# A change to a kernel

A Trainium2 kernel in raw Bass. Each change is traced through the code before it is run; then its result is given, and at the end why.

## The kernel

This version passes the check below. Parts that the changes do not touch are left out, as marked.

~~~python
import math
from contextlib import ExitStack
import concourse.bass as bass
from concourse import mybir
F32 = mybir.dt.float32
I32 = mybir.dt.int32
BF16 = mybir.dt.bfloat16
F16 = mybir.dt.float16
ALU = mybir.AluOpType
ACT = mybir.ActivationFunctionType
AX_X = mybir.AxisListType.X
P = 128
N = 3125
D = 256
# ... lines 15 to 18 left out
NPAD = NT * P
RUN = 3
GE = 2 * RUN
W = P // 2
EF = -(-E // P)
# ... lines 24 to 27 left out
HEAD_JOBS = 2 * HEAD_RUNS
HEAD = HEAD_JOBS * RUN
FIRST = HEAD + ((EF - HEAD) // RUN) // 2 * RUN
FIRST_RUNS = (FIRST - HEAD) // RUN
EG = -(-(EF - HEAD) // GE)
# ... lines 33 to 36 left out
LOW = 64
HIGH = NPAD // LOW
RING = 3
AHEAD = 2
# ... lines 41 to 48 left out
HB = 18
C0 = 768
CH0 = C0 // P
# ... lines 52 to 67 left out
    def __init__(self, eng, sem, base=0):
        self.eng, self.sem, self.base, self.n = eng, sem, base, 0
# ... lines 70 to 80 left out
    def sb(self, name, shape, dt=F32):
        return self.ctx.enter_context(self.nc.sbuf_tensor(f"{self.tag}_{name}", shape, dt))
    def ps(self, name, shape, dt=F32):
        return self.ctx.enter_context(self.nc.psum_tensor(f"{self.tag}_{name}", shape, dt))
    def sem(self, name):
        if not self.sems:
            self.ctx.callback(self.release)
        self.sems.append(self.nc.alloc_semaphore(f"{self.tag}_{name}"))
        return self.sems[-1]
# ... lines 90 to 108 left out
        self.before = m.sb("before", [P, P])
# ... lines 110 to 137 left out
def clear_unused(eng, const, rows, cleared):
    for k in range(2):
        eng.dma_start(rows[k * NPAD + N:(k + 1) * NPAD, :], const.zero[0:NPAD - N, 0:D]).then_inc(cleared, 16)
# ... lines 141 to 146 left out
class Edges:
    def __init__(self, nc, ctx, x, X, x_loaded, fills, unused, unused_cleared):
# ... lines 149 to 154 left out
        self.step = m.sb("step", [P, EG])
        self.node = m.sb("node", [P, W])
        self.apart = m.sb("apart", [P, P])
        self.row_at = m.sb("row_at", [1, 2 * EG], I32)
        self.head_at = m.sb("head_at", [1, HEAD_RUNS], I32)
        self.low, self.joint = m.sb("low", [P, HEAD], BF16), m.sb("joint", [P, HEAD])
        self.good, self.minus_good = m.sb("good", [P, 1]), m.sb("minus_good", [P, 1])
        self.strays = m.sb("strays", [1, 1], I32)
    def prepare(self, nc, const, src, dst, weight, ready_rows, table, mean, scale, share, edge_sums, later, room):
        with ExitStack() as inner:
            self.build(nc, Memory(nc, inner, "edgelist"), inner, const, src, dst, weight, ready_rows, table, mean, scale,
                       share, edge_sums, later, room)
    def build(self, nc, m, ctx, const, src, dst, weight, ready_rows, table, mean, scale, share, edge_sums, later, room):
        dst_i = m.sb("dst_i", [P, ET], I32)
        rises, linked = m.sb("rises", [P, 2 * EG]), m.sb("linked", [P, 2])
        head_i, widths, head_f = m.sb("head_i", [P, HEAD], I32), m.sb("widths", [P, HEAD_RUNS]), m.sb("head_f", [P, HEAD_RUNS])
        inside = m.sb("inside", [P, HEAD_RUNS])
        first = m.sb("first", [P, P])
        base_all = m.sb("base", [P, HEAD_JOBS + 2 * EG])
        head_base, base = base_all[:, 0:HEAD_JOBS:2], base_all[:, HEAD_JOBS:]
        fits, pads, row_f = m.sb("fits", [P, ET]), m.sb("pads", [P, ET]), m.sb("row_f", [P, 2 * EG])
        count, more, rising_too, on_link, in_head = (m.sb(n, [P, 1]) for n in ("count", "more", "rising_too", "on_link", "in_head"))
        good = self.good
# ... lines 178 to 184 stand in the diff
        p_base, p_total, p_degree, p_digit = (m.ps(n, [P, 512]) for n in ("p_base", "p_total", "p_degree", "p_digit"))
        loaded, made, chain = m.sem("loaded"), m.sem("made"), m.sem("chain")
        floated, based, counted, totalled = m.sem("floated"), m.sem("based"), m.sem("counted"), m.sem("totalled")
# ... lines 188 to 202 left out
        def _(sp):
# ... lines 204 to 207 left out
            to, of, landed = later
            sp.dma_start(to, of).then_inc(landed, 16)
# ... lines 210 to 223 left out
        def _(pool):
            pool.iota(self.node[:, :], pattern=[[1, W]], base=0, channel_multiplier=0,
                      allow_small_or_imprecise_dtypes=True).then_inc(made, 1)
            pool.iota(self.apart[:, :], pattern=[[-2 * NPAD, 2], [-1, W]], base=0, channel_multiplier=1,
                      allow_small_or_imprecise_dtypes=True).then_inc(made, 1)
            pool.iota(digit[:, :], pattern=[[1, LOW], [0, HB]], base=0, channel_multiplier=0,
# ... lines 230 to 232 left out
            for r, n in enumerate(HEAD_SPANS):
# ... lines 234 to 237 left out
        def _(dve):
# ... lines 239 to 245 left out
            c.did(dve.tensor_scalar(low_i[:, :], self.src[:, :], LOW - 1, None, ALU.bitwise_and))
# ... lines 247 to 250 left out
            for t in range(2):
                c.did(dve.tensor_copy(chosen[:, t * 3 * LOW + LOW:t * 3 * LOW + 2 * LOW],
                                      const.ident[:, :].rearrange("p (n t) -> p n t", t=2)[:, :, t]))
            dve.memset(blank[:, :], 0.0).then_inc(hot, 1)
            def one_hot(i, k):
                for of, to, w in ((low, is_low[k], LOW), (high, is_high[k], HIGH)):
                    dve.tensor_tensor(to[:, :].rearrange("p (n t) -> p n t", t=HB),
                                      digit[:, 0:w * HB].rearrange("p (n t) -> p n t", t=HB),
                                      at(of, i * HB, HB).unsqueeze(1).to_broadcast([P, w, HB]), ALU.is_equal).then_inc(hot, 1)
# ... lines 260 to 263 left out
            for j in range(2, ET // HB):
# ... lines 265 to 279 left out
            dve.wait_ge(summed, ET // HB)
            dve.tensor_copy(by_digit[:, :], p_digit[:, 0:2 * HIGH]).then_inc(split, 1)
# ... lines 282 to 430 left out
def sum_strays(nc, tag, edges, table, sums, cleared, width, weighted, edge_rows=None):
    with ExitStack() as ctx:
# ... lines 433 to 436 left out
        message, onehot = m.sb("message", [P, width]), m.sb("onehot", [P, P])
        partial = m.ps("partial", [P, 512])
        ready, indexed, gathered, featured, marked, used, added, taken, asked, stored, fitting, begun = (
            m.sem(n) for n in ("ready", "indexed", "gathered", "featured", "marked", "used", "added", "taken", "asked",
# ... lines 441 to 445 left out
        def _(pool):
            with pool.If(strays(pool) <= 0):
                pool.sem_inc(fitting, 1)
            with pool.Else():
# ... lines 450 to 452 left out
                with pool.Fori(0, ET) as t:
                    pool.wait_ge(indexed, t + 1)
                    pool.sem_inc(asked, 1)
                    pool.indirect_dma_start(out=message[:, 0:D], out_offset=None, in_=table,
                                            in_offset=bass.IndirectOffsetOnAxis(ap=index[:, 0:1], axis=0)).then_inc(gathered, 16)
        @block.scalar
        def _(act):
            with act.If(strays(act) <= 0):
                act.sem_inc(fitting, 1)
            with act.Else():
                with act.Fori(0, ET) as t:
                    act.wait_ge(taken, t + 1)
                    act.copy(index[:, 0:1], edges.src[:, bass.ds(t, 1)]).then_inc(indexed, 1)
# ... lines 466 to 482 left out
        def _(dve):
            with dve.If(strays(dve) <= 0):
                dve.sem_inc(fitting, 1)
            with dve.Else():
# ... lines 487 to 489 left out
                with dve.Fori(0, ET) as t:
                    with dve.Fori(0, NT) as w:
# ... lines 492 to 494 left out
                        if weighted:
                            dve.tensor_scalar(onehot[:, :], col, edges.dst[:, bass.ds(t, 1)], edges.weight[:, bass.ds(t, 1)],
                                              ALU.is_equal, ALU.mult).then_inc(marked, 1)
                        else:
                            dve.tensor_scalar(onehot[:, :], col, edges.dst[:, bass.ds(t, 1)], None, ALU.is_equal)\
# ... lines 500 to 505 left out
        def _(pe):
            with pe.If(strays(pe) <= 0):
                pe.sem_inc(fitting, 1)
            with pe.Else():
# ... lines 510 to 512 left out
                with pe.Fori(0, ET) as t:
                    pe.wait_ge(gathered, (t + 1) * 16)
# ... lines 515 to 517 left out
                    with pe.Fori(0, NT) as w:
# ... lines 519 to 521 left out
                        pe.matmul(partial[:, 0:width], onehot[:, :], message[:, :], start=True, stop=True).then_inc(used, 1)
                    pe.wait_ge(used, (t + 1) * NT + 1)
                    pe.sem_inc(taken, 1)
class EdgeSums:
    def __init__(self, nc, ctx, tag, edges, table, sums, cleared, width, weighted, edge_rows=None, onehot=None, ring=RING):
        m = Memory(nc, ctx, tag)
        self.ring = ring
        self.edges, self.table, self.sums, self.cleared = edges, table, sums, cleared
        self.width, self.weighted, self.edge_rows = width, weighted, edge_rows
        self.message = m.sb("message", [P, self.ring * GE * width])
# ... lines 532 to 538 stand in the diff
    def tiles(self, g):
        first = range(RUN) if g < FIRST_RUNS else ()
        return [*first, *(RUN + k for k in range(RUN) if FIRST + g * RUN + k < EF)]
    def rows(self, g):
        return slice(0 if g < FIRST_RUNS else W, P)
    def place(self, g):
        return HEAD + g * GE
    def slot(self, buf, g, size):
        k = g % self.ring
        return buf[:, k * GE * size:(k + 1) * GE * size]
    def slot_shift(self, g):
# ... lines 550 to 565 stand in the diff
    def features(self, sp, g):
        if g >= self.ring:
            sp.wait_ge(self.used, g - self.ring + 1)
        sp.dma_start(self.slot(self.message, g, self.width).rearrange("p (k a) -> p k a", a=self.width)[:, :, D:D + DE],
                     self.edge_rows[self.place(g) * P:(self.place(g) + GE) * P, :].rearrange("(k p) d -> p k d", p=P))\
            .then_inc(self.featured[g % self.ring], 16)
    def store(self, sp, g):
# ... lines 573 to 579 left out
        for h, at_row in zip(halves, row_at):
            sp.dma_start(self.sums[bass.ds(at_row, W), :], self.held(g)[h * W:(h + 1) * W, :]).then_inc(self.stored, 16)
# ... lines 582 to 584 left out
    def mark(self, dve, g):
        if g >= self.ring:
            dve.wait_ge(self.used, g - self.ring + 1)
        e, hot = self.edges, self.slot(self.onehot, g, W)
        if self.weighted:
            for k in self.tiles(g):
                t = self.place(g) + k
                ins = dve.tensor_scalar(hot[:, k * W:(k + 1) * W], e.node[:, 0:W], e.rel[:, t:t + 1], e.weight[:, t:t + 1],
                                        ALU.is_equal, ALU.mult)
            ins.then_inc(self.marked, 1)
        else:
            dve.tensor_tensor(hot.rearrange("p (k n) -> p k n", n=W), e.node[:, 0:W].unsqueeze(1).to_broadcast([P, GE, W]),
                              e.rel[:, self.place(g):self.place(g) + GE].unsqueeze(2).to_broadcast([P, GE, W]), ALU.is_equal)\
# ... lines 598 to 601 left out
    def products(self, pe, g):
        pe.wait_ge(self.marked, g + 1)
        tiles = self.tiles(g)
        pe.wait_ge(self.gathered[g % self.ring], (g // self.ring * GE + len(tiles)) * 16)
        if self.edge_rows is not None:
            pe.wait_ge(self.featured[g % self.ring], (g // self.ring + 1) * 16)
# ... lines 608 to 613 left out
        msg, hot = self.slot(self.message, g, w), self.slot(self.onehot, g, W)
        for k in sorted(tiles, key=lambda k: k % RUN):
            h = k // RUN
            mm = pe.matmul(self.partial[h * W:(h + 1) * W, 0:w], hot[:, k * W:(k + 1) * W], msg[:, k * w:(k + 1) * w],
# ... lines 618 to 622 left out
    def move(self, act, g):
# ... lines 624 to 627 left out
        act.copy(self.held(g)[of, :], self.partial[of, 0:self.width]).then_inc(self.moved, 1)
    def feed(self, sp, groups):
        for g in groups:
            if self.edge_rows is not None:
                for f in range(self.ring) if g == 0 else (g + self.ring - 1,):
                    if f < EG:
                        self.features(sp, f)
            self.store(sp, g)
    def finish(self, sp):
        sp.wait_ge(self.stored, EG * 32 - 16)
class Head:
    def __init__(self, nc, ctx, tag, edges, counts, digits, low, joint, room=None, features=None):
        m = Memory(nc, ctx, tag)
        self.edges, self.weighted, self.features_of = edges, room is not None, features
        self.counts, self.low, self.joint = counts, low, joint
        self.low_iota, self.joint_iota = digits[:, 0:3 * P].bitcast(BF16), digits[:, 3 * P:3 * P + JOINT // 2].bitcast(F16)
        if self.weighted:
            a, b = RUN * 3 * P // 2, RUN * 3 * P // 2 + 3 * HEAD
            self.pieces = [room[:, 0:a].bitcast(BF16), m.sb("pieces", [P, RUN * 3 * P], BF16)]
            self.weights, self.rest, self.piece = room[:, a:b], room[:, b:b + 2 * HEAD], room[:, b + 2 * HEAD:b + 2 * HEAD + HEAD // 2].bitcast(BF16)
# ... lines 648 to 653 left out
        self.landed = [m.sem(f"landed{k}") for k in range(2)]
# ... lines 655 to 659 left out
    def clear(self, act, const):
        act.copy(self.counts.rearrange("p (h n) -> p h n", n=P), const.zero[:, 0:P].unsqueeze(1).to_broadcast([P, NT, P]))\
            .then_inc(self.cleared, 1)
        if self.features_of is not None:
            act.copy(self.features_of[1][:, :], const.zero[0:DE + 1, 0:P]).then_inc(self.cleared, 1)
# ... lines 665 to 682 left out
    def features(self, sp, r):
# ... lines 684 to 687 left out
        sp.dma_start(self.rows[r % 2][:, :].rearrange("p (k a) -> p k a", a=DE + 1)[:, :, 0:DE],
                     self.features_of[0][r * GE * P:(r + 1) * GE * P, :].rearrange("(k p) d -> p k d", p=P))\
            .then_inc(self.landed[r % 2], 16)
# ... lines 691 to 717 left out
    def weigh(self, act, j):
# ... lines 719 to 721 left out
        for k in range(RUN):
            for p in range(3):
                w, s = p * HEAD + j * RUN + k, (k * 3 + p) * P
                ins = act.activation(self.pieces[j % 2][:, s:s + P], self.low_of(j, k), ACT.Copy, scale=self.weights[:, w:w + 1])
        ins.then_inc(self.weighed, 1)
    def products(self, pe, j):
# ... lines 728 to 741 left out
        if self.features_of is not None and j % 2:
            r, a = j // 2, DE + 1
            span = HEAD_SPANS[r]
            pe.wait_ge(self.landed[r % 2], (r // 2 + 1) * 16)
            for k in range(GE):
                mm = pe.matmul(self.sum[0:a, self.width(j):self.width(j) + span], self.rows[r % 2][:, k * a:(k + 1) * a],
                               self.places[r % 2][:, k * span:(k + 1) * span], start=(k == 0), stop=(k == GE - 1))
# ... lines 749 to 758 left out
        to = self.counts.rearrange("p (h n) -> p h n", n=P)[:, :, bass.ds(at_node, span)]
# ... lines 760 to 786 left out
def spread(groups, parts):
    n = len(groups)
    return [groups[n * k // parts:n * (k + 1) // parts] for k in range(parts)]
def qkv_channels(nc, const, X, mean, scale, share, weight, loaded, YT, stats, edge_sums, groups, counts, digits, low, joint, edge_features, counted):
    with ExitStack() as ctx:
# ... lines 792 to 797 left out
        head = Head(nc, ctx, "head0", edge_sums.edges, counts, digits, low, joint, None,
                    (edge_sums.edge_rows, edge_features))
        block = ctx.enter_context(nc.Block(no_gpsimd_drain=True))
        beside = spread(groups, CH0 * NG)
# ... lines 802 to 808 stand in the diff
            for r in range(2):
                head.features(sp, r)
            for q in range(CH0 * NG):
# ... lines 812 to 815 left out
        def _(dve):
# ... lines 817 to 823 left out
            def measure(g, q):
                dve.wait_ge(stored, g * CH0 + q + 1)
                for h in range(2):
                    s, y = (q * NG + g) * 12 + h * 6, q * NPAD + g * GN + h * GH
                    dve.bn_stats(stats[:, s:s + 6], YT[:, y:y + GH])
# ... lines 829 to 835 left out
            for g in range(NG):
                if g + 1 < NG:
                    stage(g + 1)
                for q in range(CH0):
                    measure(g, q)
                    head.on_vector(dve, g * CH0 + q)
                    for e in beside[g * CH0 + q]:
# ... lines 843 to 847 left out
        def _(pe):
            pe.wait_ge(loaded, 16)
            for g in range(NG):
# ... lines 851 to 859 left out
                for q in range(CH0):
                    if g * CH0 + q > 1:
                        pe.wait_ge(stored, g * CH0 + q - 1)
# ... lines 863 to 868 left out
                    head.on_tensor(pe, g * CH0 + q)
                    for e in beside[g * CH0 + q]:
                        edge_sums.products(pe, e)
        @block.scalar
        def _(act):
            head.clear(act, const)
            for g in range(NG):
                if g:
                    act.wait_ge(made, g * CH0)
                for t in range(GT):
                    act.wait_ge(turning, g * GT + t + 1)
                    act.copy(turned[:, :].rearrange("p (c n) -> p c n", c=2)[:, :, t * P:(t + 1) * P],
                             p_turn[:, (t % 2) * 512:(t % 2) * 512 + D].rearrange("p (c n) -> p c n", c=2)).then_inc(kept, 1)
                for q in range(CH0):
                    act.wait_ge(made, g * CH0 + q + 1)
                    y = q * NPAD + g * GN
                    act.copy(YT[:, y:y + GN].rearrange("p (h n) -> p h n", h=2),
                             p_out[q % 2][:, :].rearrange("p (h n) -> p h n", h=2)[:, :, 0:GH]).then_inc(stored, 1)
                    for e in beside[g * CH0 + q]:
                        edge_sums.move(act, e)
def mixer(nc, const, YT, stats, gamma, beta, FT, sumsq, w_dw, w_pw, w_res, b_res, edge_sums, groups, load_more, X, row_mean, counts, counted, edge_features, head_rows):
    with ExitStack() as ctx:
        m = Memory(nc, ctx, "mix")
        gamma_c, beta_c = m.sb("gamma_c", [P, CH0]), m.sb("beta_c", [P, CH0])
        pair = m.sb("pair", [P, 2 * CH0])
        mean, var, root, tmp, bn_scale, bn_shift = (m.sb(n, [P, CH0]) for n in ("mean", "var", "root", "tmp", "bn_scale", "bn_shift"))
# ... lines 895 to 907 stand in the diff
        loaded, cleared, chain, dwed, act_chain = (m.sem(n) for n in ("loaded", "cleared", "chain", "dwed", "act_chain"))
        bn_ready, bn_rooted, bn_known = m.sem("bn_ready"), m.sem("bn_rooted"), m.sem("bn_known")
        bn_loaded, res_loaded = m.sem("bn_loaded"), m.sem("res_loaded")
        relued = [m.sem(f"relued{k}") for k in range(2)]
        catted, cat_free, k_made = (m.sem(n) for n in ("catted", "cat_free", "k_made"))
        prod_ready, prod_turned, prod_kept, prod_squared, res_done, res_kept = (
            m.sem(n) for n in ("prod_ready", "prod_turned", "prod_kept", "prod_squared", "res_done", "res_kept"))
        sums_ready, prods_rooted, ft_ready = m.sem("sums_ready"), m.sem("prods_rooted"), m.sem("ft_ready")
# ... lines 916 to 918 left out
        ahead, beside = groups[:BN_GROUPS], spread(groups[BN_GROUPS:], 2 * NT + 1)
        def parts(buf, n):
            return buf[:, :].rearrange("p (g c) -> p g c", c=96)[:, :, 32 * n:32 * n + 32]
        def third(buf):
# ... lines 923 to 928 stand in the diff
        def _(sp):
            for to, of in ((gamma_c, gamma), (beta_c, beta)):
                sp.dma_start(to[:, :], of).then_inc(bn_loaded, 16)
# ... lines 932 to 936 left out
            for to, of in ((r_w, w_res), (r_b, row(b_res))):
                sp.dma_start(to[:, :], of).then_inc(res_loaded, 16)
            load_more(sp)
            edge_sums.feed(sp, groups)
# ... lines 941 to 947 stand in the diff
            c = Chain(dve, chain)
            ts, tt, stt = dve.tensor_scalar, dve.tensor_tensor, dve.scalar_tensor_tensor
            dve.memset(blocks[:, :], 0.0).then_inc(cleared, 1)
            for q in range(CH0):
# ... lines 952 to 954 left out
            c.did(ts(mean[:, :], pv[:, :, 0], NPAD / N, None, ALU.mult))
            c.step(stt(out=tmp[:, :], in0=pv[:, :, 0], scalar=-(NPAD * (NPAD - N)) / (N * N),
                       in1=pv[:, :, 0], op0=ALU.mult, op1=ALU.mult))
            c.step(stt(out=var[:, :], in0=pv[:, :, 1], scalar=NPAD / N, in1=tmp[:, :], op0=ALU.mult, op1=ALU.add))
# ... lines 959 to 968 left out
            def normed(g):
                for q in range(CH0 // 2):
# ... lines 971 to 973 left out
                for q in range(CH0 // 2):
# ... lines 975 to 978 left out
            for q in range(CH0):
# ... lines 980 to 984 left out
            def scales(n, k):
# ... lines 986 to 990 left out
                c.did(dve.tensor_reduce(k_sum[:, k * GRP:(k + 1) * GRP], kr[:, k * 512:(k + 1) * 512].rearrange("p (g c) -> p g c", c=32),
# ... lines 992 to 996 left out
            def tile(i, k):
                c.step(ts(third(den), parts(cat[k], 2), b[:, 0:1], 1e-15, ALU.mult, ALU.add))
                c.step(dve.reciprocal(den[:, :], den[:, :]))
# ... lines 1000 to 1002 left out
                c.step(tt(third(prod), parts(cat[k], 2), third(den), ALU.mult))
                stt(out=third(prod), in0=parts(cat[k], 0), scalar=0.0, in1=third(prod), op0=ALU.max, op1=ALU.mult)\
                    .then_inc(cat_free, 1)
                dve.wait_ge(cat_free, i + 1)
                tt(third(prod), third(prod), k_sum[:, k * GRP:(k + 1) * GRP].unsqueeze(2).to_broadcast([P, GRP, 32]), ALU.mult)\
                    .then_inc(prod_ready, 1)
                for e in (*beside[2 * i], *beside[2 * i + 1]):
                    if e + 2 < EG:
# ... lines 1011 to 1020 left out
            for e in beside[2 * NT]:
                if e + 2 < EG:
# ... lines 1023 to 1026 left out
            c.did(ts(c_b3[:, :], c_tmp[:, :], ATANH_MAXNORM, None, ALU.min))
            c.step(dve.reciprocal(c_tmp[:, :], c_tmp[:, :]))
            c.step(tt(c_b3[:, :], c_b3[:, :], c_tmp[:, :], ALU.mult))
            c.step(tt(c_b3[:, :], c_b3[:, :], b3[:, :], ALU.mult))
# ... lines 1031 to 1038 stand in the diff
            act.activation(root[:, :], var[:, :], ACT.Sqrt).then_inc(bn_rooted, 1)
            act.wait_ge(bn_known, 1)
            def normed(g):
                for q in range(CH0 // 2, CH0):
# ... lines 1043 to 1047 left out
            def norm(n, k):
# ... lines 1049 to 1052 left out
                act.activation(norms[:, 2 * k:2 * k + 1], sums[:, 2 * k:2 * k + 1], ACT.Sqrt)
                c.did(act.activation(norms[:, 2 * k + 1:2 * k + 2], sums[:, 2 * k + 1:2 * k + 2], ACT.Sqrt,
                                     bias=sums[:, 2 * k:2 * k + 1]))
                act.activation(kr[:, k * 512:(k + 1) * 512].rearrange("p (g c) -> p g c", c=32), parts(cat[k], 1),
# ... lines 1057 to 1063 stand in the diff
                c.step(act.activation(offset[:, :], p_mix[:, D:D + 1], ACT.Copy, scale=edges.minus_good[:, 0:1]))
                act.activation(head_rows[:, 0:D], p_mix[:, 0:D], ACT.Identity, scale=edges.good[:, 0:1], bias=offset[:, 0:1])\
                    .then_inc(head_kept, 1)
                act.activation(head_rows[:, D:], p_mix[:, D + 1:D + DE + 2], ACT.Copy, scale=edges.good[:, 0:1]).then_inc(head_kept, 1)
            def keep_prod(i):
                act.wait_ge(prod_turned, i + 1)
                act.copy(prodT[:, :], p_mix[:, :]).then_inc(prod_kept, 1)
            def square_prod(i, norms_done):
                act.wait_ge(act_chain, norms_done * 3)
                act.activation(square[:, 0:512], prod[:, :], ACT.Square, accum_out=prod_sums[:, i:i + 1]).then_inc(prod_squared, 1)
# ... lines 1074 to 1094 left out
            for i in range(NT):
                act.wait_ge(ft_ready, i + 1)
                act.activation(square[:, 0:D], FT[:, i * D:(i + 1) * D], ACT.Square, accum_out=sumsq[:, i:i + 1]).then_inc(sums_ready, 1)
# ... lines 1098 to 1100 left out
        def _(pe):
            def make_cat(n, k):
                for by in relued:
                    pe.wait_ge(by, (n // GT + 1) * (CH0 // 2))
                for q in range(CH0):
                    pe.transpose(cat[k][:, q * P:(q + 1) * P], YTile(q, n), const.ident[:, :])
                for q in range(CH0):
# ... lines 1108 to 1110 left out
            def turn_prod(i):
                pe.wait_ge(prod_ready, i + 1)
                for q in range(4):
                    mm = pe.transpose(p_mix[:, q * P:(q + 1) * P], prod[:, q * P:(q + 1) * P], const.ident[:, :])
                mm.then_inc(prod_turned, 1)
            def make_head():
                pe.wait_ge(counted, 1)
                pe.wait_ge(res_kept, HEAD_AT)
                for i in range(NT):
                    pe.matmul(p_mix[:, 0:D], counts[:, i * P:(i + 1) * P], X[:, i * D:(i + 1) * D], start=(i == 0), stop=(i == NT - 1))
                for i in range(NT):
                    mm = pe.matmul(p_mix[:, D:D + 1], counts[:, i * P:(i + 1) * P], row_mean[:, i:i + 1],
                                   start=(i == 0), stop=(i == NT - 1))
                pe.transpose(p_mix[:, D + 1:D + DE + 2], edge_features[:, :], const.ident[0:DE + 1, 0:DE + 1]).then_inc(head_made, 1)
            def make_res(i):
                pe.wait_ge(prod_kept, i + 1)
                for q in range(4):
                    mm = pe.matmul(p_mix[:, 0:D], prodT[:, q * P:(q + 1) * P], r_w[:, q * D:(q + 1) * D],
# ... lines 1129 to 1135 left out
            for i in range(NT):
# ... lines 1137 to 1150 left out
                if i:
                    pe.wait_ge(res_kept, i)
# ... lines 1153 to 1161 left out
def graph_rows(nc, const, sums, X, FT, sumsq, g_w, g_b, w_loaded, stats, behind, head_rows):
    AW = D + DE + 1
    with ExitStack() as ctx:
# ... lines 1165 to 1183 left out
        def _(sp):
# ... lines 1185 to 1188 left out
            parts, landed = behind
            sp.wait_ge(loaded[1], landings(GT, 2 * GT))
            for to, of in parts:
                sp.dma_start(to, of).then_inc(landed, 16)
        @block.gpsimd
        def _(pool):
            for g in range(NG):
                pool.wait_ge(bent, (g + 1) * GT)
                x = X[:, g * GT * D:(g + 1) * GT * D]
                pool.tensor_tensor(x, x, FT[:, g * GT * D:(g + 1) * GT * D], ALU.add).then_inc(summed, 1)
        @block.scalar
        def _(act):
            def bend(i):
                act.activation(FT[:, i * D:(i + 1) * D], FT[:, i * D:(i + 1) * D], ACT.Copy, scale=inv[:, i:i + 1]).then_inc(bent, 1)
# ... lines 1203 to 1211 left out
            for i in range(NT):
# ... lines 1213 to 1219 left out
                act.copy(aggT[i % 3][0:DE, 2 * P:], p_turn[i % 2][0:DE, 2 * P:3 * P]).then_inc(kept, 1)
# ... lines 1221 to 1308 left out
def keys_and_values(nc, const, routing, rows, cleared, X, XN, XNT, table, kv, kw, kv_bias, heads, more, edge_sums, groups, counts, digits, low, joint, room, counted):
# ... lines 1310 to 1313 left out
    with ExitStack() as ctx:
# ... lines 1315 to 1456 left out
        def _(act):
            def keep(n):
                act.wait_ge(turned, n + 1)
                act.copy(halves(XNT[:, :])[:, :, n * P:(n + 1) * P], halves(p_x[n % 2][:, 0:D])).then_inc(kept, 1)
# ... lines 1461 to 1536 left out
def attend(nc, const, XN, XNT, kv, heads, qw, qb, ow, ob, stats, edge_sums, groups, counts, counted, head_rows, late):
    with ExitStack() as ctx:
# ... lines 1539 to 1631 left out
        def _(act):
# ... lines 1633 to 1640 left out
            for i in range(NT):
# ... lines 1642 to 1646 left out
                act.copy(oT[:, :], p_t[:, 0:D]).then_inc(kept, 1)
# ... lines 1648 to 1706 left out
def feed_forward(nc, const, XN, X, w1_, w2_, b1, b2, norm_in, norm_out, measured, gamma_out, beta_out, stats_out, table,
                 table_back, edge_sums, groups):
    M = FF // P
    with ExitStack() as ctx:
# ... lines 1711 to 1742 left out
        def _(dve):
# ... lines 1744 to 1774 left out
            def marks(es):
# ... lines 1776 to 1900 left out
def neighbour_rows(nc, const, sums, table, table_back, XN, XNT, X, gw, g_bias, gamma, beta, stats_in, stats, head_rows):
# ... lines 1902 to 1904 left out
    with ExitStack() as ctx:
# ... lines 1906 to 1937 left out
        def _(act):
# ... lines 1939 to 1950 left out
            def keep(i):
# ... lines 1952 to 1954 left out
                act.copy(uT[i % 3][:, :], p_t[i % 2][:, 0:D]).then_inc(kept, 1)
# ... lines 1956 to 2085 left out
class Routing:
# ... lines 2087 to 2089 left out
        self.tiles = -(-((2 * N + ne * (P - 1)) // P) // 2) * 2
# ... lines 2091 to 2101 left out
        ts, tt, stt = dve.tensor_scalar, dve.tensor_tensor, dve.scalar_tensor_tensor
# ... lines 2103 to 2127 left out
    def build(self, nc, m, ctx, const, X, w_in, bias, table, measured, behind):
        ne, tj = self.ne, self.tiles
        W, HT = NT * ne, (NT + 1) // 2
# ... lines 2131 to 2193 left out
        def _(sp):
# ... lines 2195 to 2199 left out
            for to, of, landed in behind:
                sp.dma_start(to, of).then_inc(landed, 16)
# ... lines 2202 to 2305 left out
        def _(act):
# ... lines 2307 to 2313 left out
            def keep_logits(j):
# ... lines 2315 to 2318 left out
                act.copy(logitT[j % 2][:, 0:w * P], p_lt[j % 2][0:ne, 0:w * P]).then_inc(logits_kept, 1)
# ... lines 2320 to 2330 left out
        def _(pe):
# ... lines 2332 to 2364 left out
            pe.matmul(p_before[:, 0:W], const.before[:, :], work[:, :], start=True, stop=True).then_inc(ranked, 1)
            pe.matmul(p_total[:, 0:W], const.ones[:, :], work[:, :], start=True, stop=True).then_inc(ranked, 1)
# ... lines 2367 to 2380 left out
def gated_experts(nc, const, routing, rows_in, rows_out, up, up_loaded, down, down_loaded):
    with ExitStack() as ctx:
# ... lines 2383 to 2485 left out
        def _(dve):
# ... lines 2487 to 2489 left out
            def copy_up(w, e):
                a, b = pieces[w]
                dve.tensor_copy(own_up[:, a:b], at(up, e * U0 + a, b - a)).then_inc(up_copied, 1)
# ... lines 2493 to 2521 left out
def relu_experts(nc, const, routing, rows_in, rows_out, up, up_loaded, b1, down, down_loaded, b2):
    HQ = H1 // P
    with ExitStack() as ctx:
# ... lines 2525 to 2607 left out
        def _(act):
            def keep_x(r):
                act.wait_ge(x_turned, r + 1)
                act.copy(xT[:, :], p_x[:, :]).then_inc(x_kept, 1)
            def copy_up(r, k):
                act.copy(own_up[k][:, :], at(up, expert(act, r, k) * (2 * H1), 2 * H1)).then_inc(up_copied, 1)
# ... lines 2614 to 2784 left out
def build(nc, a, out):
    def scratch(name, rows):
        return nc.dram_tensor(name, [rows, D], F32).ap()
    with ExitStack() as ctx:
# ... lines 2789 to 2799 left out
        table0, table1 = scratch("table0", NPAD), scratch("table1", NPAD)
        moe_in, moe_out = ([scratch(f"moe_{n}{k}", r) for k in range(2)] for n, r in (("in", NPAD), ("out", 2 * NPAD)))
# ... lines 2802 to 2804 left out
        p = Memory(nc, held, "moe0")
        up, up_loaded = p.sb("up", [P, E0 * U0]), p.sem("up_loaded")
        up_parts = [(up[:, e * U0:(e + 1) * U0], a["f0_w13"][:, e * U0:(e + 1) * U0]) for e in range(E0)]
# ... lines 2808 to 2818 stand in the diff
            with ExitStack() as inner:
                p = Memory(nc, inner, "mapping")
# ... lines 2821 to 2827 stand in the diff
                             counts, digits, low, joint, edge_features, counted)
                mixer(nc, const, YT, stats, a["m0_gamma"], a["m0_beta"], XN, sumsq, a["m0_dw"], a["m0_pw"], a["m0_res"],
                      a["m0_res_b"], edge_sums, range(QKV_GROUPS, EG),
                      lambda sp: load_graph_weights(sp, g_w, g_b, a["g0_w"], a["g0_b"], g_loaded), X, mean, counts, counted,
# ... lines 2832 to 2835 left out
        with ExitStack() as part:
# ... lines 2837 to 2841 left out
            gated_experts(nc, const, routing, moe_in[0], moe_out[0], up, up_loaded, down, down_loaded)
        held.close()
        with ExitStack() as part:
# ... lines 2845 to 2853 left out
            XNT, kv, heads = p.sb("XNT", [P, 2 * NPAD]), p.sb("kv", [P, 2 * (P + 1)]), p.sb("heads", [P, 2 * HW])
            more = [(qw[:, :], a["m1_q"]), (qb[:, :], a["m1_q_b"]), (ow[:, :], a["m1_o"]), (ob[:, :], row(a["m1_o_b"]))]
            late = [(w1, a["m1_w1"]), (w2, a["m1_w2"]), (gw[:, :], a["g1_w"])]
            with ExitStack() as inner:
                p = Memory(nc, inner, "head")
                counts, digits = w12[:, 0:NT * P], w12[:, NT * P:NT * P + 3 * P + JOINT // 2]
                low, joint = p.sb("low", [P, 2 * GE * P], BF16), p.sb("joint", [P, 2 * RUN * JOINT], BF16)
                edge_sums = EdgeSums(nc, inner, "agg1", edges, table1, sums1, cleared[1], D, True, ring=RING + 1)
# ... lines 2862 to 2873 left out
        with ExitStack() as part:
            routing = Routing(nc, part, "route1", E1, gates)
            with ExitStack() as held:
                p = Memory(nc, held, "moe1")
                up, up_loaded = p.sb("up", [P, E1 * 2 * H1]), p.sem("up_loaded")
                up_parts = [(up[:, e * 2 * H1:(e + 4) * 2 * H1], a["f1_w1"][:, e * 2 * H1:(e + 4) * 2 * H1])
# ... lines 2880 to 2885 left out
                relu_experts(nc, const, routing, moe_in[1], moe_out[1], up, up_loaded, a["f1_b1"], down, down_loaded, a["f1_b2"])
# ... lines 2887 to 2892 left out
def kernel(**inputs):
# ... lines 2894 to 2897 left out
    def in_groups(v, fill):
        rows = np.full((2, EG * RUN * P, *v.shape[1:]), fill, v.dtype)
        rows[0, 0:(FIRST - HEAD) * P] = v[HEAD * P:FIRST * P]
        rows[1, 0:E - FIRST * P] = v[FIRST * P:]
        rows = rows.reshape(2, EG, RUN * P, *v.shape[1:]).swapaxes(0, 1).reshape(EG * GE * P, *v.shape[1:])
        return np.concatenate([v[0:HEAD * P], rows])
    def edge_columns(v, fill):
        return in_groups(v, fill).reshape(ET, P).T
    spare = NPAD - 1
# ... lines 2907 to 2950 left out
~~~

## The check

Each version is built for the chip and then run in the instruction-level simulator with its race detector on. The run must end, and the outputs must be finite and agree with the reference within bounds. A version can fail by a data race, a semaphore race, a deadlock, NaN or inf, wrong values, a read of memory that it has not written, or a refusal by the build. The simulator fills memory that was never written with NaN and refuses most reads of bytes that still belong to an earlier tile. The race detector takes semaphore waits and drains, with what follows from them, as order. Queue order serves between TensorE's matmuls and transposes, except in the row-tile case below; on another engine it does not order a compute instruction's write after an earlier compute instruction's read, whatever the distance. It also counts as data races, when nothing orders them, two engines on one PSUM bank and 32-partition quadrant, reads included; two matmuls from different row tiles of one tiling mode into one bank and quadrant; and two Pool instructions in which different Q7 cores both read or both write the same 16 partitions, the cores being counted from each operand's start partition. A wait on an engine's compute instruction covers its earlier compute instructions. Most reads of SBUF or PSUM bytes last written under another tensor's name are refused, padding included.

## Change 1, to the kernel above

~~~diff
--- before.py
+++ after.py
@@ -178,7 +178,9 @@
         low_i, high_i = m.sb("low_i", [P, ET], I32), m.sb("high_i", [P, ET], I32)
         low, high = m.sb("low", [P, ET], BF16), m.sb("high", [P, ET], BF16)
         digit = room[:, 2 * 3 * LOW:2 * 3 * LOW + LOW * HB // 2].bitcast(BF16)
-        is_low, is_high = ([m.sb(f"{n}{k}", [P, HB * w], BF16) for k in range(2)] for n, w in (("is_low", LOW), ("is_high", HIGH)))
+        marks = [2 * 3 * LOW + k * HB // 2 * LOW for k in (1, 2, 3)]
+        is_low = [room[:, a:a + HB // 2 * LOW].bitcast(BF16) for a in marks[:2]]
+        is_high = [room[:, marks[2] + k * HB // 2 * HIGH:marks[2] + (k + 1) * HB // 2 * HIGH].bitcast(BF16) for k in range(2)]
         by_digit, chosen = m.sb("by_digit", [P, 2 * HIGH]), room[:, 0:2 * 3 * LOW]
         blank = m.sb("blank", [P, P], BF16)
         degree, root_of = m.sb("degree", [P, NT]), m.sb("root_of", [P, NT])
@@ -532,7 +534,9 @@
         self.onehot = m.sb("onehot", [P, self.ring * GE * W]) if onehot is None else onehot
         self.shift = m.sb("shift", [P, self.ring * P])
         self.span = m.sb("span", [P, 2 * width])
+        self.rest = m.sb("rest", [P, 1])
         self.partial = m.ps("partial", [P, 512])
+        self.paused = m.sem("paused")
         self.gathered, self.featured = ([m.sem(f"{n}{k}") for k in range(ring)] for n in ("gathered", "featured"))
         self.counting, self.marked, self.shifted, self.used, self.moved, self.stored = (
             m.sem(n) for n in ("counting", "marked", "shifted", "used", "moved", "stored"))
@@ -550,16 +554,16 @@
         return self.shift[:, (g % self.ring) * P:(g % self.ring + 1) * P]
     def held(self, g):
         return self.span[:, (g % 2) * self.width:(g % 2 + 1) * self.width]
-    def landed(self, pool, g, n):
-        pool.wait_ge(self.gathered[g % self.ring], (g // self.ring * GE + n) * 16)
     def gather(self, pool, g):
         if g >= self.ring:
             pool.wait_ge(self.used, g - self.ring + 1)
         to, w = self.slot(self.message, g, self.width), self.width
-        if g:
-            self.landed(pool, g - 1, len(self.tiles(g - 1)))
-        for k in self.tiles(g):
+        for n, k in enumerate(self.tiles(g)):
             t = self.place(g) + k
+            written = self.place(g) - HEAD + n
+            if written:
+                pool.wait_ge(self.paused, written)
+            pool.memset(self.rest[:, :], 0.0).then_inc(self.paused, 1)
             pool.indirect_dma_start(out=to[:, k * w:k * w + D], out_offset=None, in_=self.table,
                                     in_offset=bass.IndirectOffsetOnAxis(ap=self.edges.src[:, t:t + 1], axis=0))\
                 .then_inc(self.gathered[g % self.ring], 16)
@@ -802,7 +806,7 @@
         @block.gpsimd
         def _(pool):
             head.number(pool)
-            for g in range(groups[0] + 1, groups[-1] + AHEAD + 1):
+            for g in range(groups[0] + 1, groups[-1] + AHEAD + 2):
                 edge_sums.gather(pool, g)
         @block.sync
         def _(sp):
@@ -895,13 +899,12 @@
         r_b = m.sb("r_b", [P, D])
         taps = m.sb("taps", [P, CH0])
         blocks = m.sb("blocks", [P, C0])
-        r_w = m.sb("r_w", [P, 4 * D])
+        r_w, kr, den = FT[:, 0:4 * D], FT[:, 4 * D:4 * D + 2 * 512], FT[:, 4 * D + 2 * 512:4 * D + 3 * 512]
         square = m.sb("square", [P, C0])
         sums, norms = m.sb("sums", [P, 4]), m.sb("norms", [P, 4])
         size, least, inv, a, b = (m.sb(n, [P, 1]) for n in ("size", "least", "inv", "a", "b"))
         k_sum = m.sb("k_sum", [P, 2 * GRP])
-        kr = m.sb("kr", [P, 2 * 512])
-        den, prod, prodT = m.sb("den", [P, 512]), m.sb("prod", [P, 512]), m.sb("prodT", [P, 512])
+        prod, prodT = m.sb("prod", [P, 512]), m.sb("prodT", [P, 512])
         b3, prod_sums, c_b3, c_tmp = (m.sb(n, [P, NT]) for n in ("b3", "prod_sums", "c_b3", "c_tmp"))
         cat = [m.ps(f"cat{k}", [P, 2 * C0]) for k in range(2)]
         p_mix = m.ps("p_mix", [P, 512])
@@ -923,6 +926,8 @@
             return buf[:, :].rearrange("p (g c) -> p g c", c=32)
         def part_of(q, g):
             return YT[:, q * NPAD + g * GN:q * NPAD + (g + 1) * GN]
+        def residual(i):
+            return YT.rearrange("p (q n) -> p q n", n=NPAD)[:, 0:2, i * P:(i + 1) * P]
         def YTile(q, n):
             return YT[:, q * NPAD + n * P:q * NPAD + (n + 1) * P]
         @block.sync
@@ -941,7 +946,7 @@
             edge_sums.finish(sp)
         @block.gpsimd
         def _(pool):
-            for g in range(groups[0] + AHEAD, EG):
+            for g in range(groups[0] + AHEAD + 1, EG):
                 edge_sums.gather(pool, g)
         @block.vector
         def _(dve):
@@ -1031,8 +1036,8 @@
             dve.wait_ge(res_kept, NT)
             dve.wait_ge(res_loaded, 32)
             for i in range(NT):
-                stt(out=FT[:, i * D:(i + 1) * D], in0=FT[:, i * D:(i + 1) * D], scalar=c_b3[:, i:i + 1], in1=r_b[:, :],
-                    op0=ALU.mult, op1=ALU.add).then_inc(ft_ready, 1)
+                stt(out=FT[:, i * D:(i + 1) * D].rearrange("p (q n) -> p q n", n=P), in0=residual(i), scalar=c_b3[:, i:i + 1],
+                    in1=r_b[:, :].rearrange("p (q n) -> p q n", n=P), op0=ALU.mult, op1=ALU.add).then_inc(ft_ready, 1)
         @block.scalar
         def _(act):
             act.wait_ge(bn_ready, 1)
@@ -1057,7 +1062,7 @@
                                ACT.Relu).then_inc(k_made, 1)
             def keep_res(i):
                 act.wait_ge(res_done, i + 1)
-                act.copy(FT[:, i * D:(i + 1) * D], p_mix[:, 0:D]).then_inc(res_kept, 1)
+                act.copy(residual(i), p_mix[:, 0:D].rearrange("p (q n) -> p q n", n=P)).then_inc(res_kept, 1)
             def keep_head():
                 edges, c = edge_sums.edges, Chain(act, head_chain)
                 act.wait_ge(head_made, 1)
@@ -2808,11 +2813,11 @@
         with ExitStack() as part:
             p = Memory(nc, part, "layer0")
             XN = p.sb("XN", [P, NT * D])
-            YT, onehot = up[:, 0:CH0 * NPAD], up[:, CH0 * NPAD:CH0 * NPAD + RING * GE * W]
+            YT, onehot = up[:, 0:CH0 * NPAD], up[:, CH0 * NPAD:CH0 * NPAD + (RING + 1) * GE * W]
             stats = p.sb("stats", [P, CH0 * NG * 12])
             head_rows, edge_features = p.sb("head_rows", [P, D + DE + 1]), p.sb("edge_features", [DE + 1, P])
             counts, counted = XN[:, NT * D - NT * P:NT * D], p.sem("counted")
-            spare = CH0 * NPAD + RING * GE * W
+            spare = CH0 * NPAD + (RING + 1) * GE * W
             low, digits = up[:, spare:spare + GE * P].bitcast(BF16), up[:, spare + GE * P:spare + GE * P + 3 * P + JOINT // 2]
             joint = XN[:, 2 * C0:2 * C0 + RUN * JOINT].bitcast(BF16)
             g_w, g_b, g_loaded = p.sb("g_w", [P, 3 * D]), p.sb("g_b", [P, D]), p.sem("g_loaded")
@@ -2821,7 +2826,7 @@
                 mean, scale, share, qkv_loaded = p.sb("mean", [P, NT]), p.sb("scale", [P, NT]), p.sb("share", [P, NT]), p.sem("qkv_loaded")
                 qkv_w = XN[:, 0:2 * C0]
                 edge_sums = EdgeSums(nc, inner, "agg0", edges, table0, sums0, cleared[0], D + DE + 1, False, a["edge_rows"],
-                                     onehot)
+                                     onehot, RING + 1)
                 edges.prepare(nc, const, a["src"], a["dst"], a["edge_weight"], YT, table0, mean, scale, share, edge_sums,
                               (qkv_w, a["m0_qkv"], qkv_loaded), XN[:, 2 * C0:])
                 qkv_channels(nc, const, X, mean, scale, share, qkv_w, qkv_loaded, YT, stats, edge_sums, range(0, QKV_GROUPS),
~~~

### Trace

1. Hunks in order.
   - `Edges.build`: `is_low` and `is_high` become bf16 views of `room`.
   - `EdgeSums.__init__`: a new `rest` [P, 1] and a new semaphore `paused`.
   - `gather`: the `landed` wait is dropped; a Pool `memset` of `rest` and a wait on `paused` come before each gather.
   - The gather ranges in `qkv_channels` and `mixer` move their boundary by one.
   - `mixer`: `r_w`, `kr` and `den` become columns of `FT`; the residual goes to `YT` through `residual(i)`, and the final `stt` and `keep_res` follow it.
   - `build`: layer 0's ring becomes `RING + 1`, with `onehot` and `spare` enlarged to match.

2. One-hot views in `room`. N = 3125 gives NT = 25, NPAD = 3200 and HIGH = 50. `room` is `XN[:, 2 * C0:]`, which is 6400 - 1536 = 4864 floats. `chosen` takes 0..384 and `digit` takes 384..960. `marks` is [960, 1536, 2112]. The two `is_low` take 960..1536 and 1536..2112; each is 576 floats, or 1152 bf16, equal to HB * LOW. The two `is_high` take 2112..2562 and 2562..3012; each is 900 bf16, equal to HB * HIGH. Everything is disjoint and inside 4864. The DMA of `later` writes `XN[:, 0:1536]`, also disjoint. Any other use of `room` would be in left-out lines.

3. Can these views collide with `counts` (XN 3200..6400)? The views cover XN 2496..4548, so they overlap it. `head.clear` writes `counts` from ScalarE in the next block. The one-hots are read by TensorE, and VectorE has `dve.wait_ge(summed, ET // HB)` before it copies the sums, so the reads are over before the edge list's block ends. All of it is one tensor, XN, so no foreign name is involved.

4. Ring of 4, gather order. The count in `written` is `g * GE + n`. With FIRST_RUNS half of the runs rounded down, only the last group can be short, so every earlier group contributes exactly six memsets. For g = 1, n = 0 the wait is `paused` >= 6, after six increments; for g = 4 it is 24. Each wait asks only for memsets already issued on the same queue, so it ends. It also orders the consecutive writes of `rest` on Pool.

5. Are all groups gathered once? The old ranges were 1..QKV_GROUPS+1 and then QKV_GROUPS+2 onwards; the new ones are 1..QKV_GROUPS+2 and then QKV_GROUPS+3 onwards. They are contiguous. The last gather in `qkv_channels` needs `used` >= (QKV_GROUPS + 2) - 4 + 1 = QKV_GROUPS - 1, which the block's own products reach. Group 0's gather is in left-out lines.

6. What did the removed `landed` wait protect? The message slot is guarded by `pool.wait_ge(self.used, g - self.ring + 1)`. The data is guarded by TensorE's wait on `gathered[g % ring]` for the full count. Could two groups on one `gathered` semaphore fill each other's count? Group g + 4 is issued only after `used` >= g + 1, and that product waited for group g's full count. Within a group all six gathers are required. No intermediate count is trusted, in keeping with the Trainium skill's DMA page, where only the full increment means landed. More gathers can now be outstanding, at most 24 of 128 rows. A remaining caller of `landed` would have to be in left-out lines.

7. The last memset of `rest` increments `paused` with no later wait on that value. Can it meet the release of the semaphore or the reuse of `rest`? Pool then issues the last gather, and that gather's completion is awaited by `products`. By the check, a wait on an engine's compute instruction covers its earlier compute instructions; whether a DMA issued from Pool counts as such, and what release does, are not printed. `mixer`'s block options are left out. This stays a small risk rather than a shown fault.

8. Features with ring 4: `feed` issues f = 0..3 at g = 0 and then g + 3, which waits for `used` >= g. Products of g need features issued at feed g - 3, so no cycle appears. `held` still alternates two halves and is unaffected.

9. `up` layout: YT is 0..19200, `onehot` 19200..20736 (4 * 6 * 64 = 1536), and `low` starts at 20736, matching `spare`. The growth is 384 floats; the width E0 * U0 is not printed. The message buffer grows by one slot of 6 * width floats, while `mixer` gives back 2560 floats and the edge list 2052. The total in `qkv_channels` cannot be formed.

10. `FT` borrowing: `r_w` is 0..1024, `kr` 1024..2048 and `den` 2048..2560. `counts` begins at 3200, so `make_head` still reads it intact. `qkv_w` and `joint` lie under the borrowed columns, but their Head and matmuls belong to the preceding block. The DMA fills `r_w`, ScalarE writes `kr` and VectorE writes `den` before their respective reads, all under the name XN.

11. Does the final loop overwrite `r_w`, `kr` or `den` too early? It follows `dve.wait_ge(res_kept, NT)`. The last `res_kept` waits for `res_done`, so every read of `r_w` is over. It also follows `prod_kept`, `prod_turned` and `prod_ready`; VectorE's reads of `den` and `kr` precede that last `prod_ready`, so they are covered by semaphores, not by queue order alone. ScalarE's writes of `kr` precede its last `res_kept`. The counts matmuls precede the last `res_done` on TensorE.

12. `residual(i)` is [P, 2, 128] in YT at columns i*128 and 3200 + i*128. Who still reads tile i there? `make_cat(i)` transposes `YTile(q, i)`, and its remaining matmuls are left out. Those TensorE reads precede `make_res(i)`, and `keep_res(i)` waits for `res_done` >= i + 1. Tile 0 frees 0..128 and 3200..3328; tile 24 frees 3072..3200 and 6272..6400. Could `normed` for a later group touch them? Groups are disjoint, and `make_cat` waited on both `relued` counts for the whole group.

13. Shapes: `act.copy` takes p_mix[:, 0:256] as [P, 2, 128], and the `stt` has three [P, 2, 128] operands. Both SBUF inputs start in quadrant 0, so the VectorE condition of the Trainium skill's vector page on quadrants is met. The expert weights overwrite YT only in `graph_rows`, after this block.

14. No certain fault appears on the printed lines. The riskiest new access is the residual in YT over tiles still being transposed, closed by `act.wait_ge(res_done, i + 1)`. Remaining doubt lies in unseen space, the unwaited last `paused` increment and unprinted callers. The forecast is a pass.

Verdict before the run: it passes the check (chance of passing: 74 in 100).

### Result

The version passed the check. It also gave the right result on a Trainium2 chip.

## Why change 1 passed

A near version failed with a semaphore race:

~~~text
SemaphoreRace: Pool (I-140) waits for semaphore $109 agg0_gathered0 >= 16, which can be met by Pool (I-134) (incremented it to 16) and also by Pool (I-137) (incremented it to 32): on hardware the wait may pass after either.
~~~

From that version to this one (the hunks that bear on the fault; 9 others are left out):

~~~diff
--- before.py
+++ after.py
@@ -533,5 +535,7 @@
         self.shift = m.sb("shift", [P, self.ring * P])
         self.span = m.sb("span", [P, 2 * width])
+        self.rest = m.sb("rest", [P, 1])
         self.partial = m.ps("partial", [P, 512])
+        self.paused = m.sem("paused")
         self.gathered, self.featured = ([m.sem(f"{n}{k}") for k in range(ring)] for n in ("gathered", "featured"))
         self.counting, self.marked, self.shifted, self.used, self.moved, self.stored = (
@@ -551,6 +555,4 @@
     def held(self, g):
         return self.span[:, (g % 2) * self.width:(g % 2 + 1) * self.width]
-    def landed(self, pool, g, n):
-        pool.wait_ge(self.gathered[g % self.ring], (g // self.ring * GE + n) * 16)
     def gather(self, pool, g):
         if g >= self.ring:
@@ -558,9 +560,9 @@
         to, w = self.slot(self.message, g, self.width), self.width
         for n, k in enumerate(self.tiles(g)):
-            if n > 1:
-                self.landed(pool, g, n - 1)
-            elif g:
-                self.landed(pool, g - 1, len(self.tiles(g - 1)) - 1 + n)
             t = self.place(g) + k
+            written = self.place(g) - HEAD + n
+            if written:
+                pool.wait_ge(self.paused, written)
+            pool.memset(self.rest[:, :], 0.0).then_inc(self.paused, 1)
             pool.indirect_dma_start(out=to[:, k * w:k * w + D], out_offset=None, in_=self.table,
                                     in_offset=bass.IndirectOffsetOnAxis(ap=self.edges.src[:, t:t + 1], axis=0))\
~~~

The version could most easily have broken in how `gather` paces Pool. In the near version the third gather of group 0 (n = 2) ran `self.landed(pool, g, n - 1)`, a wait for 1 * 16 on `gathered0`, after two gathers had each been issued with +16. The increments of either could go into that 16. That matches the message: I-140 waits for >= 16, which I-134 or I-137 can meet. The rule is the message's: a wait must not be one that different increments can meet. The Trainium skill's DMA page supports it, since with two DMAs in flight on one semaphore the later one's early engine completions can fill the count before the earlier has fully landed.

Now Pool waits on `paused`, through `pool.wait_ge(self.paused, written)`. Only memsets increment it, and `written` equals every memset issued so far: 1 before the second gather, 6 before group 1. One set of increments can meet it.

The data is still guarded by the wait in `products`, for `(g // self.ring * GE + len(tiles)) * 16`. That is every gather issued on that semaphore by then, because group g + 4 is issued only after `used` >= g + 1. The kernel before the change was protected by waiting for the whole previous group, `len(self.tiles(g - 1))`.

The trace in hindsight. The forecast was right. Step 6 decided it ("No intermediate count is trusted"), with step 4 for the exact `paused` counts. Recounted: the view bounds, 24 outstanding gathers, 2052 and 2560 floats, and the gather ranges all hold.

Step 14 names the residual in YT as the riskiest access; the near version shows that the semaphore pacing of `gather` was the likelier break, which step 6 had closed.

Steps 11 and 12 rest partly on left-out lines of the `mixer` loops, and step 13 on the left-out call of `graph_rows`. The pass settles, for this program, the space doubts of step 9 and the unwaited last `paused` increment of step 7.

To carry over. When a change re-paces DMAs that share one semaphore, check at each wait that every increment its value does not count is ordered after the wait or after the increments it counts; a smaller value with several DMAs in flight that nothing orders can be met by any of them.
